# Last batch's tail: second value half split into two column quarters, gate pre-scaled on ScalarE, final residual shared between VectorE and GpSimd

A Trainium2 kernel in raw Bass, reviewed for correctness before it was run.

## The reference

~~~python
import numpy as np
import jax
import jax.numpy as jnp
def _softmax(x, axis=-1):
    return jax.nn.softmax(x, axis=axis)
def _gelu(x):
    return jax.nn.gelu(x, approximate=True)
def _silu(x):
    return jax.nn.silu(x)
def _sigmoid(x):
    return jax.nn.sigmoid(x)
def _layernorm(x, axis=-1, eps=1e-05):
    m = jnp.mean(x, axis=axis, keepdims=True)
    v = jnp.var(x, axis=axis, keepdims=True)
    return (x - m) / jnp.sqrt(v + eps)
def _scatter_add(tgt, idx, src, axis=0):
    return tgt.at[idx].add(src)
def _segment_sum(src, seg, n):
    return jax.ops.segment_sum(src, seg, n)
kernel_name = 'mk_adaln_d1_jaxref_r4_645181'
def setup_inputs(seed: int=0):
    np.random.seed(seed)
    _w = jnp.asarray
    def _L0_attn_setup():
        import jax, jax.numpy as jnp
        import numpy as np
        DT_MAX = 10.0
        RATE_EPS = 0.0001
        def _ssm_forward(x, W_in, W_state, W_dt, b_dt, A_log, W_C, D, W_out):
            B, L, d_model = x.shape
            ug = jnp.einsum('bld,ed->ble', x, W_in)
            u, gate = jnp.split(ug, 2, axis=-1)
            b_t = jnp.einsum('bld,nd->bln', u, W_state)
            dt_t = jnp.minimum(jax.nn.softplus(jnp.einsum('bld,nd->bln', u, W_dt) + b_dt), DT_MAX)
            rate = jax.nn.softplus(A_log) + RATE_EPS
            decay = jnp.clip(jnp.exp(-dt_t * rate), 0.0, 1.0)
            def step(h, inp):
                d_t, bt = inp
                h = d_t * h + (1.0 - d_t) * bt
                return (h, h)
            h0 = jnp.zeros((B, b_t.shape[-1]), x.dtype)
            xs = (jnp.swapaxes(decay, 0, 1), jnp.swapaxes(b_t, 0, 1))
            _, hs = jax.lax.scan(step, h0, xs)
            hs = jnp.swapaxes(hs, 0, 1)
            y = jnp.einsum('bln,dn->bld', hs, W_C)
            z = y * jax.nn.silu(gate) + x * D
            return jnp.einsum('bld,ed->ble', z, W_out)
        key = jax.random.key(seed)
        ks = jax.random.split(key, 8)
        B, L, D_MODEL, D_STATE = (4, 512, 256, 128)
        s = lambda fan_in: 1.0 / np.sqrt(fan_in)
        return {'x': jax.random.normal(ks[0], (B, L, D_MODEL), jnp.float32), 'W_in': jax.random.normal(ks[1], (2 * D_MODEL, D_MODEL), jnp.float32) * s(D_MODEL), 'W_state': jax.random.normal(ks[2], (D_STATE, D_MODEL), jnp.float32) * s(D_MODEL), 'W_dt': jax.random.normal(ks[3], (D_STATE, D_MODEL), jnp.float32) * s(D_MODEL), 'b_dt': jax.random.normal(ks[4], (D_STATE,), jnp.float32) * s(D_MODEL), 'A_log': jnp.zeros((D_STATE,), jnp.float32), 'W_C': jax.random.normal(ks[5], (D_MODEL, D_STATE), jnp.float32) * s(D_STATE), 'D': jnp.ones((D_MODEL,), jnp.float32), 'W_out': jax.random.normal(ks[6], (D_MODEL, D_MODEL), jnp.float32) * s(D_MODEL)}
    _L0_attn_in = _L0_attn_setup()
    def _L0_ffn_setup():
        import jax, jax.numpy as jnp
        import numpy as np
        DIM = 256
        def _reference_tuple_inner(x, W_r, W_k, W_v, mu_r, mu_k):
            B, T, C = x.shape
            x_prev = jnp.concatenate([jnp.zeros((B, 1, C), x.dtype), x[:, :-1, :]], axis=1)
            xr = mu_r * x + (1.0 - mu_r) * x_prev
            xk = mu_k * x + (1.0 - mu_k) * x_prev
            r = jax.nn.sigmoid(jnp.einsum('btc,dc->btd', xr, W_r))
            k = jnp.einsum('btc,dc->btd', xk, W_k)
            k_act = jnp.square(jax.nn.relu(k))
            out = r * jnp.einsum('btc,dc->btd', k_act, W_v)
            new_state = x[:, -1, :]
            return (out, new_state)
        key = jax.random.key(seed)
        ks = jax.random.split(key, 6)
        B, T, C = (8, 512, DIM)
        x = jax.random.normal(ks[0], (B, T, C), dtype=jnp.float32)
        s = 1.0 / np.sqrt(C)
        W_r = jax.random.uniform(ks[1], (C, C), jnp.float32, -s, s)
        W_k = jax.random.uniform(ks[2], (C, C), jnp.float32, -s, s)
        W_v = jax.random.uniform(ks[3], (C, C), jnp.float32, -s, s)
        mu_r = jax.random.uniform(ks[4], (C,), jnp.float32)
        mu_k = jax.random.uniform(ks[5], (C,), jnp.float32)
        return {'x': x, 'W_r': W_r, 'W_k': W_k, 'W_v': W_v, 'mu_r': mu_r, 'mu_k': mu_k}
    _L0_ffn_in = _L0_ffn_setup()
    _L0_c = _w((lambda *s: np.random.randn(*s).astype(np.float32) * 0.05)(16, 256))
    _L0_wmod = _w((lambda *s: np.random.randn(*s).astype(np.float32) * 0.05)(256, 6 * 256) * 256 ** (-0.5))
    _d = {'L0_attn_x': _L0_attn_in['x'], 'L0_attn_W_in': _L0_attn_in['W_in'], 'L0_attn_W_state': _L0_attn_in['W_state'], 'L0_attn_W_dt': _L0_attn_in['W_dt'], 'L0_attn_b_dt': _L0_attn_in['b_dt'], 'L0_attn_A_log': _L0_attn_in['A_log'], 'L0_attn_W_C': _L0_attn_in['W_C'], 'L0_attn_D': _L0_attn_in['D'], 'L0_attn_W_out': _L0_attn_in['W_out'], 'L0_ffn_W_r': _L0_ffn_in['W_r'], 'L0_ffn_W_k': _L0_ffn_in['W_k'], 'L0_ffn_W_v': _L0_ffn_in['W_v'], 'L0_ffn_mu_r': _L0_ffn_in['mu_r'], 'L0_ffn_mu_k': _L0_ffn_in['mu_k'], 'L0_c': _L0_c, 'L0_wmod': _L0_wmod}
    _x0 = _d['L0_attn_x']
    _d['L0_attn_x'] = jax.random.normal(jax.random.fold_in(jax.random.key(seed), 1), (16, 512, 256), dtype=_x0.dtype)
    del _x0
    return _d
def reference(L0_attn_x, L0_attn_W_in, L0_attn_W_state, L0_attn_W_dt, L0_attn_b_dt, L0_attn_A_log, L0_attn_W_C, L0_attn_D, L0_attn_W_out, L0_ffn_W_r, L0_ffn_W_k, L0_ffn_W_v, L0_ffn_mu_r, L0_ffn_mu_k, L0_c, L0_wmod):
    def _L0_attn_ref(x, W_in, W_state, W_dt, b_dt, A_log, W_C, D, W_out):
        import jax, jax.numpy as jnp
        import numpy as np
        DT_MAX = 10.0
        RATE_EPS = 0.0001
        def _ssm_forward(x, W_in, W_state, W_dt, b_dt, A_log, W_C, D, W_out):
            B, L, d_model = x.shape
            ug = jnp.einsum('bld,ed->ble', x, W_in)
            u, gate = jnp.split(ug, 2, axis=-1)
            b_t = jnp.einsum('bld,nd->bln', u, W_state)
            dt_t = jnp.minimum(jax.nn.softplus(jnp.einsum('bld,nd->bln', u, W_dt) + b_dt), DT_MAX)
            rate = jax.nn.softplus(A_log) + RATE_EPS
            decay = jnp.clip(jnp.exp(-dt_t * rate), 0.0, 1.0)
            def step(h, inp):
                d_t, bt = inp
                h = d_t * h + (1.0 - d_t) * bt
                return (h, h)
            h0 = jnp.zeros((B, b_t.shape[-1]), x.dtype)
            xs = (jnp.swapaxes(decay, 0, 1), jnp.swapaxes(b_t, 0, 1))
            _, hs = jax.lax.scan(step, h0, xs)
            hs = jnp.swapaxes(hs, 0, 1)
            y = jnp.einsum('bln,dn->bld', hs, W_C)
            z = y * jax.nn.silu(gate) + x * D
            return jnp.einsum('bld,ed->ble', z, W_out)
        return _ssm_forward(x, W_in, W_state, W_dt, b_dt, A_log, W_C, D, W_out)
    def _L0_ffn_ref(x, W_r, W_k, W_v, mu_r, mu_k):
        import jax, jax.numpy as jnp
        import numpy as np
        DIM = 256
        def _reference_tuple_inner(x, W_r, W_k, W_v, mu_r, mu_k):
            B, T, C = x.shape
            x_prev = jnp.concatenate([jnp.zeros((B, 1, C), x.dtype), x[:, :-1, :]], axis=1)
            xr = mu_r * x + (1.0 - mu_r) * x_prev
            xk = mu_k * x + (1.0 - mu_k) * x_prev
            r = jax.nn.sigmoid(jnp.einsum('btc,dc->btd', xr, W_r))
            k = jnp.einsum('btc,dc->btd', xk, W_k)
            k_act = jnp.square(jax.nn.relu(k))
            out = r * jnp.einsum('btc,dc->btd', k_act, W_v)
            new_state = x[:, -1, :]
            return (out, new_state)
        return _reference_tuple_inner(x, W_r, W_k, W_v, mu_r, mu_k)[0]
    x = L0_attn_x
    mod = (_silu(L0_c) @ L0_wmod).reshape(L0_c.shape[0], 6, 1, -1)
    sa, ca, ga, sb, cb, gb = (mod[:, 0], mod[:, 1], mod[:, 2], mod[:, 3], mod[:, 4], mod[:, 5])
    ga = (2 * (ga >= 0) - 1) * jnp.maximum(jnp.abs(ga), 0.25)
    gb = (2 * (gb >= 0) - 1) * jnp.maximum(jnp.abs(gb), 0.25)
    h = _layernorm(x, axis=-1) * (1 + ca) + sa
    x = x + ga * _L0_attn_ref(h, L0_attn_W_in, L0_attn_W_state, L0_attn_W_dt, L0_attn_b_dt, L0_attn_A_log, L0_attn_W_C, L0_attn_D, L0_attn_W_out)
    h = _layernorm(x, axis=-1) * (1 + cb) + sb
    x = x + gb * _L0_ffn_ref(h, L0_ffn_W_r, L0_ffn_W_k, L0_ffn_W_v, L0_ffn_mu_r, L0_ffn_mu_k)
    return x
_drawn_inputs = setup_inputs
def setup_inputs(seed=0):
    import zlib
    import numpy as np
    out = dict(_drawn_inputs(seed))
    spreads = {'L0_attn_A_log': (0.0, 0.8), 'L0_attn_D': (1.0, 0.2)}
    factors = {'L0_attn_b_dt': 8.0,
     'L0_ffn_W_r': 8.0,
     'L0_ffn_W_k': 3.13,
     'L0_ffn_W_v': 2.869,
     'L0_ffn_mu_r': 8.0,
     'L0_ffn_mu_k': 5.186}
    for name, (base, spread) in spreads.items():
        noise = np.random.default_rng([zlib.crc32(name.encode()), seed]).standard_normal(out[name].shape)
        drawn = base * np.exp(spread * noise) if base else spread * noise
        out[name] = jnp.asarray(drawn.astype(out[name].dtype))
    for name, factor in factors.items():
        out[name] = (out[name] * factor).astype(out[name].dtype)
    return out
~~~

## The kernel before

This version passed the check below.

Parts that the change does not touch are left out, as marked.

~~~python
from contextlib import ExitStack
import numpy as np
import concourse.bass as bass
from concourse import mybir
F32 = mybir.dt.float32
F32R = mybir.dt.float32r
BF16 = mybir.dt.bfloat16
ALU = mybir.AluOpType
ACT = mybir.ActivationFunctionType
P = 128
EPS = 1e-5
RATE_EPS = 1e-4
DT_MAX = 10.0
GATE_MIN = 0.25
def before(eng, sem, count):
    if count > 0:
        eng.wait_ge(sem, count)
def adaln_block(nc, x_tok_d, x_ch_d, w_d, wmod_d, c_d, cols_d, ident_d, out_d):
    NB, T, C = x_tok_d.shape
    CH = C // P
    TT = T // P
    NS = P
    EXP_MAX = float(np.expm1(DT_MAX))
    with ExitStack() as ctx:
        def sb(name, shape, dt=F32):
            return ctx.enter_context(nc.sbuf_tensor(name, shape, dt))
        def sem(name):
            return ctx.enter_context(nc.semaphore(name))
# ... lines 29 to 34 left out
        IN_U, DT_STATE, GATE = 0, C, C + 2 * NS
        MIX_K, MIX_R, MIX_V, OUT = 0, C, 2 * C, 3 * C
# ... lines 37 to 59 left out
        KEY, REC = 0, 1
# ... lines 61 to 67 left out
        shift1 = sb("shift1", [P, 2, TT])
        xn1 = sb("xn1", [P, TT, C])
        stats2 = sb("stats2", [P, 2, TT, 6])
        mv2 = sb("mv2", [P, 2, 5, TT])
        rstd2 = sb("rstd2", [P, 2, TT])
        xn2 = sb("xn2", [P, TT, C])
        shift2 = sb("shift2", [P, TT])
        neg_mean2 = sb("neg_mean2", [P, TT])
        h = sb("h", [P, 2, CH, T])
        h_hi = sb("h_hi", [P, CH, T], F32R)
        h_lo = sb("h_lo", [P, CH, T], F32R)
        dt = sb("dt", [P, T])
        decay = sb("decay", [P, T])
        state = sb("state", [P, T])
        state_hi = sb("state_hi", [P, T], F32R)
        state_lo = sb("state_lo", [P, T], F32R)
        silu = sb("silu", [P, CH, T])
        z = sb("z", [P, CH, T])
        z_hi = sb("z_hi", [P, CH, T], F32R)
        z_lo = sb("z_lo", [P, CH, T], F32R)
        prev = sb("prev", [P, 2, CH, T + 1])
        xk = sb("xk", [P, CH, T])
        xk_hi = sb("xk_hi", [P, CH, T], F32R)
        xk_lo = sb("xk_lo", [P, CH, T], F32R)
        xr = sb("xr", [P, CH, T])
        xr_hi = sb("xr_hi", [P, CH, T], F32R)
        xr_lo = sb("xr_lo", [P, CH, T], F32R)
        k_act = sb("k_act", [P, CH, T])
        k_hi = sb("k_hi", [P, CH, T], F32R)
        k_lo = sb("k_lo", [P, CH, T], F32R)
        r_gate = sb("r_gate", [P, CH, T])
        x2 = wmod[:].rearrange("p a b -> p (a b)")[:, 0:2 * CH * T].rearrange("p (q c t) -> p q c t", q=2, c=CH)
        WHOLE, LAST = 2, NB - 1
        slot = [ctx.enter_context(nc.psum_tensor(f"slot{i}", [P, CH, T], F32)) for i in range(4)]
        ps_front, ps_y = slot[0], slot[0]
        ps_o, ps_r = slot[1], slot[1]
        ps_n = slot[2]
        def ps_h(k):
            return slot[1] if 0 < k <= WHOLE else slot[0]
        def ps_gate(k):
            return slot[3] if k <= WHOLE else slot[2]
        def ps_x1(k):
            return (slot[2] if k == 0 else slot[3] if k < LAST else slot[0])[:].rearrange("p a b -> p (a b)").rearrange("p (t c) -> p t c", t=TT)
        def ps_v(k):
            return slot[3] if k < LAST else slot[2]
        def ps_k(k):
            return slot[2] if k < LAST else slot[0]
        s_w, s_wgate, s_wl, s_wy = sem("w_in"), sem("w_gate_in"), sem("w_late_in"), sem("w_y_in")
        s_wmod, s_wmod2, s_cols, s_c, s_id = sem("wmod_first_in"), sem("wmod_rest_in"), sem("cols_in"), sem("c_in"), sem("ident_in")
        s_xt = sems("x_tok_in", 3)
        s_xc = sems("x_ch_in", 2)
        s_out = sems("x2_out", 2)
        zeros_ok, consts_ok, csilu_ok, front_ps, front_ok = sem("zeros_ok"), sem("consts_ok"), sem("csilu_ok"), sem("front_ps"), sem("front_ok")
        mod1_ps, mod1_ok, mod_ps, mod_ok, mod_step = sem("mod1_ps"), sem("mod1_ok"), sem("mod_ps"), sem("mod_ok"), sem("mod_step")
        rate_step, rate_exp, rate_ln, rate_ok = sem("rate_step"), sem("rate_exp"), sem("rate_ln"), sem("rate_ok")
        wsplit_hi, wsplit_lo = sem("wsplit_hi"), sem("wsplit_lo")
        wl_hi_ok, wl_lo_ok, wy_hi_ok, wy_lo_ok = sem("wl_hi_ok"), sem("wl_lo_ok"), sem("wy_hi_ok"), sem("wy_lo_ok")
        mix_step, mix_ok = sem("mix_step"), sem("mix_ok")
        t1_ps, dt_ps, b_ps, g_ps, y_ps, o_ps = sem("t1_ps"), sem("dt_ps"), sem("b_ps"), sem("g_ps"), sem("y_ps"), sem("o_ps")
        t2_ps, t3_half_ps, t3_ps, k_half_ps, k_ps, r_ps, v_half_ps, v_ps = sem("t2_ps"), sem("t3_half_ps"), sem("t3_ps"), sem("k_half_ps"), sem("k_ps"), sem("r_ps"), sem("v_half_ps"), sem("v_ps")
        xn1a_ok, h0_ok, h_ok, hhi_ok, e_ok, l_ok, decay_ok = sem("xn1a_ok"), sem("h0_ok"), sem("h_ok"), sem("hhi_ok"), sem("e_ok"), sem("l_ok"), sem("decay_ok")
        shi_ok, silu_ok, tanh_ok, khi_ok, relu_ok, kact_ok = sem("shi_ok"), sem("silu_ok"), sem("tanh_ok"), sem("khi_ok"), sem("relu_ok"), sem("kact_ok")
        zhi_ok, prev_ok, xkhi_ok, xrhi_ok = sems("zhi_ok"), sems("prev_ok"), sems("xkhi_ok"), sems("xrhi_ok")
        st1_ok, mv1_ok, xn1b_ok = sem("st1_ok"), sem("mv1_ok"), sem("xn1b_ok")
        st2_ok, halves2_ok, spread2_ok, mv2_ok = sem("st2_ok"), sem("halves2_ok"), sem("spread2_ok"), sem("mv2_ok")
        xn2a_ok, xn2b_ok = sem("xn2a_ok"), sem("xn2b_ok")
        shift2_ok, half_k_ok = sem("shift2_ok"), sems("half_k_ok")
        half_relu_ok = sems("half_relu_ok")
        khi_half_ok = sems("khi_half_ok")
        clip_ok, drive_ok, state_ok, yg_ok, rv_ok = sem("clip_ok"), sem("drive_ok"), sem("state_ok"), sem("yg_ok"), sem("rv_ok")
        z_ok, x1_ok, xk_ok, xr_ok, x2_ok = sems("z_ok"), sems("x1_ok"), sems("xk_ok"), sems("xr_ok"), sems("x2_ok")
        spread1_ok, slo_ok, rstd1_ok, shift1_ok, rstd2_ok, first_ok = sem("spread1_ok"), sem("slo_ok"), sem("rstd1_ok"), sem("shift1_ok"), sem("rstd2_ok"), sem("first_ok")
        hlo_ok, zlo_ok, xklo_ok, xrlo_ok, klo_ok = sems("hlo_ok"), sems("zlo_ok"), sems("xklo_ok"), sems("xrlo_ok"), sems("klo_ok")
        def col(j):
            return cols[:, j:j + 1]
        def mod_at(j, k):
            return mod[:, j, k:k + 1]
        def live(k):
            return 0 <= k < NB
        STEPS = range(3, NB + 4)
        def split(k):
# ... lines 149 to 151 left out
        def _(sp):
            def load_tokens(k):
                sp.dma_start(x_tok[:, k % 3], x_tok_d[k].rearrange("(t p) c -> p t c", p=P)).then_inc(s_xt[k % 3], 16)
            def load_channels(k):
                sp.dma_start(x_ch[:, k % 2], x_ch_d[k].rearrange("(c p) t -> p c t", p=P)).then_inc(s_xc[k % 2], 16)
            load_tokens(0)
            w_early_d = w_d[:, 0:CH * 3 * C].rearrange("p (c n) -> p c n", c=CH)
            sp.dma_start(w_early[:, :, 0:GATE], w_early_d[:, :, 0:GATE]).then_inc(s_w, 16)
            wmod_cols = wmod_d.rearrange("(c p) n -> p c n", p=P)
            sp.dma_start(wmod[:, :, 0:2 * C], wmod_cols[:, :, 0:2 * C]).then_inc(s_wmod, 16)
            sp.dma_start(w_early[:, :, GATE:], w_early_d[:, :, GATE:]).then_inc(s_wgate, 16)
            load_tokens(1)
            sp.dma_start(w_y, w_d[:, CH * 7 * C:]).then_inc(s_wy, 16)
            sp.dma_start(wmod[:, :, 2 * C:], wmod_cols[:, :, 2 * C:]).then_inc(s_wmod2, 16)
            load_tokens(2)
            sp.dma_start(w_in[:, CH * 3 * C:CH * 7 * C], w_d[:, CH * 3 * C:CH * 7 * C]).then_inc(s_wl, 16)
            load_channels(0)
            load_channels(1)
            for s in range(0, NB + 4):
                a, b, d = s, s - 1, s - 3
                if live(a + 3) and live(a):
                    sp.wait_ge(xn1a_ok, a + 1)
                    sp.wait_ge(xn1b_ok, a + 1)
                    load_tokens(a + 3)
                if live(d):
                    if d < NB - 1:
                        sp.wait_ge(x2_ok[1], d + 1)
                        sp.wait_ge(x2_ok[0], d + 1)
                        sp.dma_start(out_d[d].rearrange("(c p) t -> p c t", p=P), x2[:, d % 2]).then_inc(s_out[d % 2], 16)
                    else:
                        for c in (0, 1):
                            sp.wait_ge(x2_ok[c], d + 1)
                            sp.dma_start(out_d[d, c * P:(c + 1) * P], x2[:, d % 2, c]).then_inc(s_out[d % 2], 16)
                if live(b) and live(b + 2):
                    sp.wait_ge(x1_ok[0], b + 1)
                    sp.wait_ge(x1_ok[1], b + 1)
                    load_channels(b + 2)
            sp.wait_ge(s_out[0], 16 * (NB // 2))
            sp.wait_ge(s_out[1], 16 * (NB // 2 + 1))
        @block.tensor
        def _(pe):
            def half(outs, w, at, x, c, first=False, last=False):
                for d, out in enumerate(outs):
                    ins = nc.tensor.matmul(out, w[:, c, at + d * P:at + (d + 1) * P], x[:, c, :], start=first, stop=last)
                return ins
            def to_channels(out, x, tiles=range(TT)):
                for c in range(CH):
                    for t in tiles:
                        last = nc.tensor.transpose(out[:, c, t * P:(t + 1) * P], x[:, t, c * P:(c + 1) * P], ident[:])
                return last
            def modulation(first, n, out):
                for j in range(n):
                    for c in range(CH):
                        last = nc.tensor.matmul(out[:, j * NB:(j + 1) * NB], wmod[:, c, (first + j) * P:(first + j + 1) * P],
                                                c_silu[:, c * NB:(c + 1) * NB], start=(c == 0), stop=(c == CH - 1))
                return last
            def keep_warm(out, n):
# ... lines 209 to 285 left out
            pe.wait_ge(csilu_ok, 1)
            modulation(0, 4, slot[2][:, 0, :]).then_inc(mod1_ps, 1)
            pe.wait_ge(s_id, 16)
            first_norm(0)
# ... lines 290 to 333 left out
            for s in STEPS:
                a, b, c, d = s, s - 1, s - 2, s - 3
                if d == LAST:
# ... lines 337 to 339 left out
                    for j in range(CH):
                        for i in range(CH):
                            pe.wait_ge(xk_ok[i], d + 1)
                            last = half([k_out[j]], w_late, MIX_K + j * P, xk, i, first=(i == 0), last=(i == CH - 1))
                        last.then_inc(k_half_ps if j == 0 else k_ps, 1)
                    pe.wait_ge(klo_ok[0], d)
                    half(v_out(d - 1), wl_hi, MIX_V, k_lo, 0)
                    pe.wait_ge(klo_ok[1], d)
                    half(v_out(d - 1), wl_hi, MIX_V, k_lo, 1, last=True).then_inc(v_ps, 1)
                elif live(d):
                    if d == 0:
# ... lines 351 to 366 left out
                if split(c):
                    pe.wait_ge(zlo_ok[1], c - WHOLE + 1)
                    half(o_out, wl_hi, OUT, z_lo, 1, last=True).then_inc(o_ps, 1)
                if live(b) and b > WHOLE:
                    pe.wait_ge(hhi_ok, b)
# ... lines 372 to 381 left out
                if live(d) and d < LAST:
                    pe.wait_ge(xklo_ok[1], d + 1)
                    half(k_out, wl_hi, MIX_K, xk_lo, 1, last=True).then_inc(k_ps, 1)
                if live(b) and b > WHOLE:
                    pe.wait_ge(hlo_ok[0], b)
# ... lines 387 to 391 left out
                if live(d):
                    pe.wait_ge(xrhi_ok[0], d + 1)
                    if not live(c):
                        pe.wait_ge(tanh_ok, d)
                    half(r_out, wl_hi, MIX_R, xr_hi, 0, first=True)
                    half(r_out, wl_lo, MIX_R, xr_hi, 0)
# ... lines 398 to 427 left out
                if live(c) and c < LAST:
                    pe.wait_ge(xn2a_ok, c + 1)
                    if live(b):
                        pe.wait_ge(silu_ok, b + 1)
                        if b == WHOLE:
                            pe.wait_ge(relu_ok, d + 1)
                    else:
                        pe.wait_ge(relu_ok, d + 1)
                    to_channels(ps_n, xn2, range(0, TT // 2))
                if live(d):
                    pe.wait_ge(xrlo_ok[1], d + 1)
                    half(r_out, wl_hi, MIX_R, xr_lo, 1, last=True).then_inc(r_ps, 1)
                if live(c) and c < LAST:
                    pe.wait_ge(xn2b_ok, c + 1)
                    to_channels(ps_n, xn2, range(TT // 2, TT)).then_inc(t3_ps, 1)
                if d == LAST:
                    for done in xr_ok:
                        pe.wait_ge(done, d + 1)
                    for j in range(CH):
                        for i in range(CH):
                            pe.wait_ge(khi_half_ok[i], 1)
                            half([v_out(d)[j]], wl_hi, MIX_V + j * P, k_hi, i, first=(i == 0))
                            half([v_out(d)[j]], wl_lo, MIX_V + j * P, k_hi, i)
                        for i in range(CH):
                            pe.wait_ge(klo_ok[i], d + 1)
                            last = half([v_out(d)[j]], wl_hi, MIX_V + j * P, k_lo, i, last=(i == CH - 1))
                        last.then_inc(v_half_ps if j == 0 else v_ps, 1)
                elif live(d):
                    pe.wait_ge(khi_ok, d + 1)
                    if c == LAST:
                        pe.wait_ge(x2_ok[0], d)
                        pe.wait_ge(x2_ok[1], d)
                    for i in range(CH):
                        half(v_out(d), wl_hi, MIX_V, k_hi, i, first=(i == 0))
                        half(v_out(d), wl_lo, MIX_V, k_hi, i)
                        if c == LAST and i == 0:
                            pe.wait_ge(relu_ok, d + 1)
                            pe.wait_ge(xn2a_ok, c + 1)
                            pe.wait_ge(xn2b_ok, c + 1)
                            for j in range(CH):
                                for t in range(TT):
                                    last = nc.tensor.transpose(ps_n[:, j, t * P:(t + 1) * P], xn2[:, t, j * P:(j + 1) * P], ident[:])
                                last.then_inc(t3_half_ps if j == 0 else t3_ps, 1)
                if live(a):
                    first_norm(a)
# ... lines 473 to 486 left out
                if live(d) and d < LAST - 1:
                    pe.wait_ge(klo_ok[1], d + 1)
                    half(v_out(d), wl_hi, MIX_V, k_lo, 1, last=True).then_inc(v_ps, 1)
                if split(b):
                    pe.wait_ge(zhi_ok[1], b - WHOLE + 1)
# ... lines 492 to 497 left out
        def _(act):
# ... lines 499 to 504 left out
            act.wait_ge(rate_step, 2)
            nc.scalar.activation(rate[:, 1:2], rate[:, 0:1], ACT.Exp, scale=-1.0).then_inc(rate_exp, 1)
            act.wait_ge(rate_exp, 1)
            nc.scalar.activation(rate[:, 2:3], rate[:, 1:2], ACT.Ln, bias=1.0).then_inc(rate_ln, 1)
            def gate(k):
                act.wait_ge(r_ps, k + 1)
                before(act, rv_ok, k)
                nc.scalar.activation(r_gate[:], ps_r[:], ACT.Tanh, scale=0.5).then_inc(tanh_ok, 1)
            def ln1_apply(k):
                act.wait_ge(shift1_ok, k + 1)
# ... lines 515 to 528 left out
            def exponential(k):
                act.wait_ge(dt_ps, k + 1)
                nc.scalar.activation(dt[:], ps_front[:, 0, :], ACT.Exp, bias=col(B_DT)).then_inc(e_ok, 1)
            def decays(k):
                act.wait_ge(clip_ok, k + 1)
                nc.scalar.activation(dt[:], dt[:], ACT.Ln, bias=1.0).then_inc(l_ok, 1)
                act.wait_ge(l_ok, k + 1)
                before(act, state_ok, k)
                if k == 0:
                    act.wait_ge(rate_ok, 1)
                nc.scalar.activation(decay[:], dt[:], ACT.Exp, scale=rate[:, 0:1]).then_inc(decay_ok, 1)
            def rounded_xk(k, i):
                act.wait_ge(xk_ok[i], k + 1)
# ... lines 542 to 559 left out
            for at in (MIX_K, MIX_R):
                nc.scalar.copy(wl_hi[:, :, at:at + C], w_late[:, :, at:at + C]).then_inc(wl_hi_ok, 1)
            act.wait_ge(t1_ps, 2)
            modulated(1, 0)
# ... lines 564 to 570 left out
            for at in (MIX_V, OUT):
                nc.scalar.copy(wl_hi[:, :, at:at + C], w_late[:, :, at:at + C]).then_inc(wl_hi_ok, 1)
            act.wait_ge(s_wy, 16)
            nc.scalar.copy(wy_hi[:], w_y).then_inc(wy_hi_ok, 1)
# ... lines 575 to 593 left out
            for s in STEPS:
# ... lines 595 to 637 left out
                if live(d):
# ... lines 639 to 644 left out
                    if d < LAST:
                        nc.scalar.activation(k_hi[:], k_act[:], ACT.Square).then_inc(khi_ok, 1)
                    else:
                        for i in range(CH):
                            act.wait_ge(k_half_ps if i == 0 else k_ps, 1 if i == 0 else d + 1)
                            nc.scalar.activation(k_act[:, i], ps_k(d)[:, i], ACT.Relu).then_inc(half_relu_ok[i], 1)
                            act.wait_ge(half_relu_ok[i], 1)
                            nc.scalar.activation(k_hi[:, i], k_act[:, i], ACT.Square).then_inc(khi_half_ok[i], 1)
                            nc.scalar.activation(k_act[:, i], k_act[:, i], ACT.Square).then_inc(half_k_ok[i], 1)
                if live(b):
                    if b > WHOLE:
                        gate_silu(b)
                if c == LAST:
                    act.wait_ge(shift2_ok, 1)
                    act.wait_ge(t3_ps, c)
                    for t in range(TT // 2, TT):
                        last = nc.scalar.activation(xn2[:, t, :], ps_x1(c)[:, t, :], ACT.Identity, bias=shift2[:, t:t + 1], scale=rstd2[:, c % 2, t:t + 1])
                    last.then_inc(xn2b_ok, 1)
                if live(d) and d < LAST:
                    nc.scalar.activation(k_act[:], k_act[:], ACT.Square).then_inc(kact_ok, 1)
                if live(d) and c < LAST or d == LAST:
                    gate(d)
                if live(c) and c < LAST:
                    act.wait_ge(t3_ps, c + 1)
                    before(act, xk_ok[0], c)
                    previous(KEY, 0, c)
                    before(act, xr_ok[0], c)
                    previous(REC, 0, c).then_inc(prev_ok[0], 1)
                if split(b):
                    act.wait_ge(z_ok[0], b + 1)
                    before(act, o_ps, b)
                    nc.scalar.copy(z_hi[:, 0], z[:, 0]).then_inc(zhi_ok[0], 1)
                if live(c) and c < LAST:
                    before(act, xr_ok[1], c)
                    previous(REC, 1, c)
                    before(act, xk_ok[1], c)
                    previous(KEY, 1, c).then_inc(prev_ok[1], 1)
                if c == LAST:
                    act.wait_ge(t3_half_ps, 1)
                    act.wait_ge(xk_ok[0], c)
                    previous(KEY, 0, c).then_inc(prev_ok[0], 1)
# ... lines 686 to 696 left out
        def _(dve):
# ... lines 698 to 705 left out
            def mean_variance(st, mv, st_ok, halves_ok, spread_ok, mv_ok, k):
                dve.wait_ge(st_ok, k + 1)
                nc.vector.tensor_tensor(mv[:, 2, :], st[:, :, 1], st[:, :, 4], ALU.subtract)
                nc.vector.scalar_tensor_tensor(mv[:, 3, :], st[:, :, 2], EPS * C, st[:, :, 5], ALU.add, ALU.add).then_inc(halves_ok, 1)
                dve.wait_ge(halves_ok, k + 1)
                nc.vector.scalar_tensor_tensor(mv[:, 0, :], mv[:, 2, :], -0.5, st[:, :, 1], ALU.mult, ALU.add)
                if k == LAST:
                    nc.vector.scalar_tensor_tensor(neg_mean2[:], mv[:, 2, :], 0.5, st[:, :, 1], ALU.mult, ALU.subtract)
                nc.vector.scalar_tensor_tensor(mv[:, 4, :], mv[:, 2, :], 0.25, mv[:, 2, :], ALU.mult, ALU.mult).then_inc(spread_ok, 1)
                dve.wait_ge(spread_ok, k + 1)
                nc.vector.scalar_tensor_tensor(mv[:, 1, :], mv[:, 3, :], 1.0 / C, mv[:, 4, :], ALU.mult, ALU.add).then_inc(mv_ok, 1)
            def ln1_stats(k):
                dve.wait_ge(s_xt[k % 3], 16 * (k // 3 + 1))
# ... lines 719 to 735 left out
            def rest_of_modulation():
# ... lines 737 to 743 left out
                nc.vector.scalar_tensor_tensor(mod[:, GATE1:GATE1 + CH, :], gate_sgn[:, 0:CH], -1.0, gate_abs[:, 0:CH], ALU.add, ALU.mult)
                nc.vector.scalar_tensor_tensor(mod[:, GATE2:GATE2 + CH, :], gate_sgn[:, 6:6 + CH], -1.0, gate_abs[:, 6:6 + CH], ALU.add, ALU.mult).then_inc(mod_ok, 1)
                for mix, mu in ((KEY, MU_K), (REC, MU_R)):
                    for i in range(CH):
# ... lines 748 to 751 left out
                last.then_inc(mix_ok, 1)
            def residual(k, i):
                nc.vector.scalar_tensor_tensor(x2[:, k % 2, i], ps_v(k)[:, i], mod_at(GATE2 + i, k), x1[:, k % 3, i, :], ALU.mult, ALU.add).then_inc(x2_ok[i], 1)
            def after_attention(k):
                dve.wait_ge(o_ps, k + 1)
                dve.wait_ge(s_xc[k % 2], 16 * (k // 2 + 1))
                for i in (1, 0):
                    before(dve, x2_ok[i], k - 2)
                    nc.vector.scalar_tensor_tensor(x1[:, k % 3, i, :], ps_o[:, i, :], mod_at(GATE1 + i, k), x_ch[:, k % 2, i, :], ALU.mult, ALU.add).then_inc(x1_ok[i], 1)
            def mixed(x, mix, i, k, done):
                nc.vector.scalar_tensor_tensor(x[:, i, :], ps_n[:, i, :], mix_now[:, mix, i, k:k + 1], prev[:, mix, i, 0:T], ALU.mult, ALU.add).then_inc(done, 1)
            def clipped(k):
                dve.wait_ge(e_ok, k + 1)
                nc.vector.tensor_scalar(dt[:], dt[:], EXP_MAX, None, ALU.min).then_inc(clip_ok, 1)
            def driven(k):
                dve.wait_ge(decay_ok, k + 1)
                dve.wait_ge(b_ps, k + 1)
                nc.vector.scalar_tensor_tensor(ps_front[:, 1, :], decay[:], 1.0, ps_front[:, 1, :], ALU.subtract, ALU.mult).then_inc(drive_ok, 1)
            def scanned(k):
                dve.wait_ge(drive_ok, k + 1)
                if split(k - 1):
                    dve.wait_ge(slo_ok, k - WHOLE)
                else:
                    before(dve, y_ps, k)
                nc.vector.tensor_tensor_scan(state[:], decay[:], ps_front[:, 1, :], 0.0, ALU.mult, ALU.subtract).then_inc(state_ok, 1)
            def gated(k):
                dve.wait_ge(y_ps, k + 1)
# ... lines 779 to 782 left out
                for i in range(CH):
                    if split(k - 1):
                        dve.wait_ge(zlo_ok[i], k - WHOLE)
                    else:
                        before(dve, o_ps, k)
                    nc.vector.scalar_tensor_tensor(z[:, i, :], h[:, k % 2, i, :], col(D0 + i), ps_y[:, i, :], ALU.mult, ALU.add).then_inc(z_ok[i], 1)
            def after_transpose(k):
                dve.wait_ge(t2_ps, k + 1)
# ... lines 791 to 816 left out
            dve.wait_ge(s_cols, 16)
            nc.vector.tensor_scalar(rate[:, 1:2], col(A_LOG), -1.0, None, ALU.mult).then_inc(rate_step, 1)
            dve.wait_ge(rate_step, 1)
            nc.vector.tensor_tensor(rate[:, 0:1], rate[:, 1:2], col(A_LOG), ALU.max).then_inc(rate_step, 1)
            ln1_apply(0)
            dve.wait_ge(front_ps, 1)
            nc.vector.tensor_copy(w_front[:], slot[1][:, :, 0:2 * NS]).then_inc(front_ok, 1)
            dve.wait_ge(mod1_ps, 1)
            chained(mod_step, nc.vector.tensor_copy(mod[:, 0:4, :], slot[2][:, 0, 0:4 * NB].rearrange("p (j b) -> p j b", b=NB)))
            nc.vector.tensor_scalar(mod[:, 2:4, :], mod[:, 2:4, :], 1.0, None, ALU.add).then_inc(mod1_ok, 1)
            dve.wait_ge(front_ok, 1)
            nc.vector.tensor_copy(wf_hi[:, :, 0:2 * NS], w_front[:])
# ... lines 829 to 833 left out
            dve.wait_ge(rate_ln, 1)
            nc.vector.tensor_scalar(rate[:, 0:1], col(A_LOG), 0.0, RATE_EPS, ALU.max, ALU.add).then_inc(rate_step, 1)
            dve.wait_ge(rate_step, 3)
            nc.vector.tensor_tensor(rate[:, 0:1], rate[:, 0:1], rate[:, 2:3], ALU.add).then_inc(rate_step, 1)
            dve.wait_ge(rate_step, 4)
            nc.vector.tensor_scalar(rate[:, 0:1], rate[:, 0:1], -1.0, None, ALU.mult).then_inc(rate_ok, 1)
            ln1_stats(1)
            clipped(0)
# ... lines 842 to 872 left out
            for s in STEPS:
                a, b, c, d = s, s - 1, s - 2, s - 3
                if live(b) and b > WHOLE:
                    scanned(b)
                if live(c):
                    normalised(c)
                if live(b):
                    gated(b)
                if live(c) and c < LAST:
                    mixing(c, 0)
                    mixing(c, 1)
                if c == LAST:
                    mixing_last(c)
                if live(a + 2):
                    ln1_stats(a + 2)
                if d == LAST:
                    for i in (1,):
                        dve.wait_ge(half_k_ok[i], 1)
                        dve.wait_ge(khi_half_ok[i], 1)
                        dve.wait_ge(v_ps, d)
                        nc.vector.tensor_tensor(k_lo[:, i], k_act[:, i], k_hi[:, i].bitcast(F32), ALU.subtract).then_inc(klo_ok[i], 1)
                    dve.wait_ge(tanh_ok, d + 1)
                    dve.wait_ge(s_out[d % 2], 16 * (d // 2))
                    for i, v_done in ((0, v_half_ps), (1, v_ps)):
                        dve.wait_ge(v_done, 1 if i == 0 else d + 1)
                        nc.vector.scalar_tensor_tensor(ps_v(d)[:, i], r_gate[:, i], 1.0, ps_v(d)[:, i], ALU.add, ALU.mult).then_inc(rv_ok, 1)
                        dve.wait_ge(rv_ok, d + 1 + i)
                        residual(d, i)
                elif live(d):
                    dve.wait_ge(v_ps, d + 1)
                    dve.wait_ge(tanh_ok, d + 1)
                    nc.vector.scalar_tensor_tensor(ps_v(d)[:], r_gate[:], 1.0, ps_v(d)[:], ALU.add, ALU.mult).then_inc(rv_ok, 1)
                if live(a + 2):
                    ln1_mean_variance(a + 2)
                if b == LAST:
                    after_attention(b)
                if live(d) and d < LAST:
                    dve.wait_ge(rv_ok, d + 1)
                    before(dve, s_out[d % 2], 16 * (d // 2))
                    for i in range(CH):
                        residual(d, i)
                if live(b) and b < LAST:
                    after_attention(b)
                if live(a + 1):
                    ln1_apply(a + 1)
                if live(a):
# ... lines 919 to 924 left out
        def _(pool):
            def low_part(lo, x, hi, there, used, done, k):
                pool.wait_ge(there, k + 1)
                before(pool, used, k)
                nc.gpsimd.tensor_tensor(lo, x, hi.bitcast(F32), ALU.subtract).then_inc(done, 1)
            def ln1_scale(k):
                pool.wait_ge(mv1_ok, k + 1)
                before(pool, xn1a_ok, k - 1)
                before(pool, xn1b_ok, k - 1)
                nc.gpsimd.tensor_scalar(spread1[:, k % 2, 0, :], mv1[:, k % 2, :, 0], -1.0, None, ALU.mult)
                nc.gpsimd.tensor_scalar(spread1[:, k % 2, 1, :], mv1[:, k % 2, :, 1], EPS, None, ALU.add).then_inc(spread1_ok, 1)
                pool.wait_ge(spread1_ok, k + 1)
                nc.gpsimd.tensor_tensor(rstd1[:, k % 2], spread1[:, k % 2, 1, :], half_neg[:], ALU.pow).then_inc(rstd1_ok, 1)
                pool.wait_ge(rstd1_ok, k + 1)
                nc.gpsimd.tensor_tensor(shift1[:, k % 2], spread1[:, k % 2, 0, :], rstd1[:, k % 2], ALU.mult).then_inc(shift1_ok, 1)
            def weight_low_part(n, at):
                pool.wait_ge(wl_hi_ok, n)
                nc.gpsimd.tensor_tensor(wl_lo[:, :, at:at + C], w_late[:, :, at:at + C], wl_hi[:, :, at:at + C].bitcast(F32), ALU.subtract).then_inc(wl_lo_ok, 1)
            nc.gpsimd.memset(zeros[:], 0.0).then_inc(zeros_ok, 1)
            pool.wait_ge(consts_ok, 1)
            def second_scale(k):
                pool.wait_ge(mv2_ok, k + 1)
                before(pool, xn2a_ok, k - 1)
                before(pool, xn2b_ok, k - 1)
                nc.gpsimd.tensor_tensor(rstd2[:, k % 2], mv2[:, k % 2, 1, :], half_neg[:], ALU.pow).then_inc(rstd2_ok, 1)
                if k == LAST:
                    pool.wait_ge(rstd2_ok, k + 1)
                    nc.gpsimd.tensor_tensor(shift2[:], neg_mean2[:], rstd2[:, k % 2], ALU.mult).then_inc(shift2_ok, 1)
                if k == 0:
                    pool.wait_ge(mix_ok, 1)
                for x_done in (*xk_ok, *xr_ok):
                    before(pool, x_done, k)
                nc.gpsimd.tensor_copy(prev[:, :, :, 0], mix_first[:, :, :, k]).then_inc(first_ok, 1)
            def low_state(k):
                pool.wait_ge(shi_ok, k - WHOLE + 1)
                pool.wait_ge(y_ps, k)
                nc.gpsimd.tensor_tensor(state_lo[:], state[:], state_hi[:].bitcast(F32), ALU.subtract).then_inc(slo_ok, 1)
            def low_h(k):
                for i in range(CH):
                    pool.wait_ge(hhi_ok, k)
                    pool.wait_ge(g_ps, k)
                    nc.gpsimd.tensor_tensor(h_lo[:, i], h[:, k % 2, i], h_hi[:, i].bitcast(F32), ALU.subtract).then_inc(hlo_ok[i], 1)
            ln1_scale(0)
            ln1_scale(1)
# ... lines 969 to 975 left out
            weight_low_part(4, OUT)
            pool.wait_ge(wy_hi_ok, 1)
            nc.gpsimd.tensor_tensor(wy_lo[:], w_y, wy_hi[:].bitcast(F32), ALU.subtract).then_inc(wy_lo_ok, 1)
            for s in STEPS:
                a, b, c, d = s, s - 1, s - 2, s - 3
# ... lines 981 to 989 left out
                if c == LAST:
                    low_part(xr_lo[:, 1], xr[:, 1], xr_hi[:, 1], xrhi_ok[1], r_ps, xrlo_ok[1], d)
                if live(c):
                    second_scale(c)
                if live(d) and c != LAST:
                    low_part(xr_lo[:, 1], xr[:, 1], xr_hi[:, 1], xrhi_ok[1], r_ps, xrlo_ok[1], d)
                if split(b) and b > WHOLE:
                    low_state(b)
                if live(a + 1):
                    ln1_scale(a + 1)
                if d == LAST:
                    pool.wait_ge(half_k_ok[0], 1)
                    pool.wait_ge(khi_half_ok[0], 1)
                    pool.wait_ge(v_ps, d)
                    nc.gpsimd.tensor_tensor(k_lo[:, 0], k_act[:, 0], k_hi[:, 0].bitcast(F32), ALU.subtract).then_inc(klo_ok[0], 1)
                elif live(d):
                    for i in range(CH):
                        low_part(k_lo[:, i], k_act[:, i], k_hi[:, i], kact_ok, v_ps, klo_ok[i], d)
                if split(b):
                    for i in range(CH):
                        pool.wait_ge(zhi_ok[i], b - WHOLE + 1)
                        pool.wait_ge(o_ps, b)
                        nc.gpsimd.tensor_tensor(z_lo[:, i], z[:, i], z_hi[:, i].bitcast(F32), ALU.subtract).then_inc(zlo_ok[i], 1)
def kernel(**inputs):
    import concourse.bacc as bacc
    from concourse.bass_utils import run_bass_kernel_spmd
    a = {name.replace("L0_", "").replace("attn_", "").replace("ffn_", ""): np.asarray(v) for name, v in inputs.items()}
    C = a["x"].shape[2]
    def halves(w):
        return w.reshape(-1, P, w.shape[1]).transpose(1, 0, 2).reshape(P, -1)
    x = np.ascontiguousarray(a["x"])
    arrays = {
        "x_tok": x,
        "x_ch": np.ascontiguousarray(x.transpose(0, 2, 1)),
        "weights": np.ascontiguousarray(np.concatenate([
            halves(np.concatenate([a["W_in"][:C], a["W_dt"].T, a["W_state"].T, a["W_in"][C:].T], axis=1)),
            halves(np.concatenate([a["W_k"].T, a["W_r"].T, a["W_v"].T, a["W_out"].T], axis=1)),
# ... lines 1027 to 1036 left out
    aps = [nc.dram_tensor(name, v.shape, F32, kind="ExternalInput").ap() for name, v in arrays.items()]
    out = nc.dram_tensor("x2_out", arrays["x_ch_in"].shape, F32, kind="ExternalOutput").ap()
# ... lines 1039 to 1042 left out
~~~

## The change

The tail of the last batch is shortened so that the final multiply, add and store overlap with the last matmuls. Channel half 1 of the value product is computed in two 256-column pieces held in different PSUM banks (`v_end`), so VectorE can finish one piece while TensorE fills the other. ScalarE folds the output gate into `(1 + tanh)` ahead of time in `r_last`, which leaves one multiply and one add per piece. GpSimd adds the residual of channel half 0 from the SBUF tile `rv`, and the store goes out as three DMAs.

~~~diff
--- before.py
+++ after.py
@@ -82,8 +82,10 @@
         state_hi = sb("state_hi", [P, T], F32R)
         state_lo = sb("state_lo", [P, T], F32R)
         silu = sb("silu", [P, CH, T])
         z = sb("z", [P, CH, T])
+        rv = sb("rv", [P, T])
+        r_last = sb("r_last", [P, CH, T])
         z_hi = sb("z_hi", [P, CH, T], F32R)
         z_lo = sb("z_lo", [P, CH, T], F32R)
         prev = sb("prev", [P, 2, CH, T + 1])
         xk = sb("xk", [P, CH, T])
@@ -111,8 +113,10 @@
         def ps_v(k):
             return slot[3] if k < LAST else slot[2]
         def ps_k(k):
             return slot[2] if k < LAST else slot[0]
+        quarter = [slice(0, T // 2), slice(T // 2, T)]
+        v_end = [slot[2][:, 1, 0:T // 2], slot[1][:, 1, T // 2:]]
         s_w, s_wgate, s_wl, s_wy = sem("w_in"), sem("w_gate_in"), sem("w_late_in"), sem("w_y_in")
         s_wmod, s_wmod2, s_cols, s_c, s_id = sem("wmod_first_in"), sem("wmod_rest_in"), sem("cols_in"), sem("c_in"), sem("ident_in")
         s_xt = sems("x_tok_in", 3)
         s_xc = sems("x_ch_in", 2)
@@ -126,8 +130,9 @@
         t1_ps, dt_ps, b_ps, g_ps, y_ps, o_ps = sem("t1_ps"), sem("dt_ps"), sem("b_ps"), sem("g_ps"), sem("y_ps"), sem("o_ps")
         t2_ps, t3_half_ps, t3_ps, k_half_ps, k_ps, r_ps, v_half_ps, v_ps = sem("t2_ps"), sem("t3_half_ps"), sem("t3_ps"), sem("k_half_ps"), sem("k_ps"), sem("r_ps"), sem("v_half_ps"), sem("v_ps")
         xn1a_ok, h0_ok, h_ok, hhi_ok, e_ok, l_ok, decay_ok = sem("xn1a_ok"), sem("h0_ok"), sem("h_ok"), sem("hhi_ok"), sem("e_ok"), sem("l_ok"), sem("decay_ok")
         shi_ok, silu_ok, tanh_ok, khi_ok, relu_ok, kact_ok = sem("shi_ok"), sem("silu_ok"), sem("tanh_ok"), sem("khi_ok"), sem("relu_ok"), sem("kact_ok")
+        scaled_ok = sem("scaled_ok")
         zhi_ok, prev_ok, xkhi_ok, xrhi_ok = sems("zhi_ok"), sems("prev_ok"), sems("xkhi_ok"), sems("xrhi_ok")
         st1_ok, mv1_ok, xn1b_ok = sem("st1_ok"), sem("mv1_ok"), sem("xn1b_ok")
         st2_ok, halves2_ok, spread2_ok, mv2_ok = sem("st2_ok"), sem("halves2_ok"), sem("spread2_ok"), sem("mv2_ok")
         xn2a_ok, xn2b_ok = sem("xn2a_ok"), sem("xn2b_ok")
@@ -178,17 +183,20 @@
                         sp.wait_ge(x2_ok[1], d + 1)
                         sp.wait_ge(x2_ok[0], d + 1)
                         sp.dma_start(out_d[d].rearrange("(c p) t -> p c t", p=P), x2[:, d % 2]).then_inc(s_out[d % 2], 16)
                     else:
-                        for c in (0, 1):
-                            sp.wait_ge(x2_ok[c], d + 1)
-                            sp.dma_start(out_d[d, c * P:(c + 1) * P], x2[:, d % 2, c]).then_inc(s_out[d % 2], 16)
+                        sp.wait_ge(x2_ok[1], d + 1)
+                        sp.dma_start(out_d[d, P:, quarter[0]], x2[:, d % 2, 1, quarter[0]]).then_inc(s_out[d % 2], 16)
+                        sp.wait_ge(x2_ok[0], d + 1)
+                        sp.dma_start(out_d[d, :P], x2[:, d % 2, 0]).then_inc(s_out[d % 2], 16)
+                        sp.wait_ge(x2_ok[1], d + 2)
+                        sp.dma_start(out_d[d, P:, quarter[1]], x2[:, d % 2, 1, quarter[1]]).then_inc(s_out[d % 2], 16)
                 if live(b) and live(b + 2):
                     sp.wait_ge(x1_ok[0], b + 1)
                     sp.wait_ge(x1_ok[1], b + 1)
                     load_channels(b + 2)
             sp.wait_ge(s_out[0], 16 * (NB // 2))
-            sp.wait_ge(s_out[1], 16 * (NB // 2 + 1))
+            sp.wait_ge(s_out[1], 16 * (NB // 2 + 2))
         @block.tensor
         def _(pe):
             def half(outs, w, at, x, c, first=False, last=False):
                 for d, out in enumerate(outs):
@@ -442,17 +450,27 @@
                     to_channels(ps_n, xn2, range(TT // 2, TT)).then_inc(t3_ps, 1)
                 if d == LAST:
                     for done in xr_ok:
                         pe.wait_ge(done, d + 1)
-                    for j in range(CH):
+                    for j in (0,):
                         for i in range(CH):
                             pe.wait_ge(khi_half_ok[i], 1)
                             half([v_out(d)[j]], wl_hi, MIX_V + j * P, k_hi, i, first=(i == 0))
                             half([v_out(d)[j]], wl_lo, MIX_V + j * P, k_hi, i)
                         for i in range(CH):
                             pe.wait_ge(klo_ok[i], d + 1)
                             last = half([v_out(d)[j]], wl_hi, MIX_V + j * P, k_lo, i, last=(i == CH - 1))
-                        last.then_inc(v_half_ps if j == 0 else v_ps, 1)
+                        last.then_inc(v_half_ps, 1)
+                    pe.wait_ge(x2_ok[0], d)
+                    pe.wait_ge(x2_ok[1], d)
+                    for q in range(2):
+                        at = MIX_V + P
+                        for i in range(CH):
+                            nc.tensor.matmul(v_end[q], wl_hi[:, i, at:at + P], k_hi[:, i, quarter[q]], start=(i == 0), stop=False)
+                            nc.tensor.matmul(v_end[q], wl_lo[:, i, at:at + P], k_hi[:, i, quarter[q]], start=False, stop=False)
+                        for i in range(CH):
+                            last = nc.tensor.matmul(v_end[q], wl_hi[:, i, at:at + P], k_lo[:, i, quarter[q]], start=False, stop=(i == CH - 1))
+                        last.then_inc(v_ps, 1)
                 elif live(d):
                     pe.wait_ge(khi_ok, d + 1)
                     if c == LAST:
                         pe.wait_ge(x2_ok[0], d)
@@ -661,10 +679,16 @@
                         last = nc.scalar.activation(xn2[:, t, :], ps_x1(c)[:, t, :], ACT.Identity, bias=shift2[:, t:t + 1], scale=rstd2[:, c % 2, t:t + 1])
                     last.then_inc(xn2b_ok, 1)
                 if live(d) and d < LAST:
                     nc.scalar.activation(k_act[:], k_act[:], ACT.Square).then_inc(kact_ok, 1)
-                if live(d) and c < LAST or d == LAST:
+                if live(d) and c < LAST:
                     gate(d)
+                if d == LAST:
+                    act.wait_ge(r_ps, d + 1)
+                    for i in range(CH):
+                        nc.scalar.activation(r_gate[:, i], ps_r[:, i], ACT.Tanh, scale=0.5).then_inc(tanh_ok, 1)
+                        act.wait_ge(tanh_ok, d + 1 + i)
+                        nc.scalar.activation(r_last[:, i], r_gate[:, i], ACT.Identity, bias=mod_at(GATE2 + i, d), scale=mod_at(GATE2 + i, d)).then_inc(scaled_ok, 1)
                 if live(c) and c < LAST:
                     act.wait_ge(t3_ps, c + 1)
                     before(act, xk_ok[0], c)
                     previous(KEY, 0, c)
@@ -890,15 +914,18 @@
                         dve.wait_ge(half_k_ok[i], 1)
                         dve.wait_ge(khi_half_ok[i], 1)
                         dve.wait_ge(v_ps, d)
                         nc.vector.tensor_tensor(k_lo[:, i], k_act[:, i], k_hi[:, i].bitcast(F32), ALU.subtract).then_inc(klo_ok[i], 1)
-                    dve.wait_ge(tanh_ok, d + 1)
+                    dve.wait_ge(scaled_ok, 1)
                     dve.wait_ge(s_out[d % 2], 16 * (d // 2))
-                    for i, v_done in ((0, v_half_ps), (1, v_ps)):
-                        dve.wait_ge(v_done, 1 if i == 0 else d + 1)
-                        nc.vector.scalar_tensor_tensor(ps_v(d)[:, i], r_gate[:, i], 1.0, ps_v(d)[:, i], ALU.add, ALU.mult).then_inc(rv_ok, 1)
-                        dve.wait_ge(rv_ok, d + 1 + i)
-                        residual(d, i)
+                    dve.wait_ge(v_half_ps, 1)
+                    nc.vector.tensor_tensor(rv[:], r_last[:, 0], ps_v(d)[:, 0], ALU.mult).then_inc(rv_ok, 1)
+                    dve.wait_ge(scaled_ok, 2)
+                    for q in range(2):
+                        dve.wait_ge(v_ps, d + 1 + q)
+                        nc.vector.tensor_tensor(v_end[q], r_last[:, 1, quarter[q]], v_end[q], ALU.mult).then_inc(rv_ok, 1)
+                        dve.wait_ge(rv_ok, d + 2 + q)
+                        nc.vector.tensor_tensor(x2[:, d % 2, 1, quarter[q]], x1[:, d % 3, 1, quarter[q]], v_end[q], ALU.add).then_inc(x2_ok[1], 1)
                 elif live(d):
                     dve.wait_ge(v_ps, d + 1)
                     dve.wait_ge(tanh_ok, d + 1)
                     nc.vector.scalar_tensor_tensor(ps_v(d)[:], r_gate[:], 1.0, ps_v(d)[:], ALU.add, ALU.mult).then_inc(rv_ok, 1)
@@ -1004,8 +1031,12 @@
                     nc.gpsimd.tensor_tensor(k_lo[:, 0], k_act[:, 0], k_hi[:, 0].bitcast(F32), ALU.subtract).then_inc(klo_ok[0], 1)
                 elif live(d):
                     for i in range(CH):
                         low_part(k_lo[:, i], k_act[:, i], k_hi[:, i], kact_ok, v_ps, klo_ok[i], d)
+                if d == LAST:
+                    pool.wait_ge(rv_ok, d + 1)
+                    pool.wait_ge(s_out[d % 2], 16 * (d // 2))
+                    nc.gpsimd.tensor_tensor(x2[:, d % 2, 0], rv[:], x1[:, d % 3, 0, :], ALU.add).then_inc(x2_ok[0], 1)
                 if split(b):
                     for i in range(CH):
                         pool.wait_ge(zhi_ok[i], b - WHOLE + 1)
                         pool.wait_ge(o_ps, b)
~~~

## The check

The check is the build for the chip, then a run in the instruction-level simulator with its race detector on. The run must end, and the outputs must be finite and agree with the reference within bounds. The ways it can end:

A. it passes
B. a data race: two accesses to the same memory (SBUF, PSUM or DRAM) that nothing orders, a PSUM bank conflict among them
C. a semaphore race: a wait that different increments can meet, or an increment or clear that is not ordered with a wait and can change what the wait sees
D. deadlock or hang: instructions wait on each other for ever, whether the build finds the cycle, the simulator stops, or the run times out
E. NaN or inf turns up in an output or on the way
F. wrong values: finite, but they differ from the reference by more than the check allows
G. a read of memory that was never written or still holds another tile's data, or an access out of bounds
H. the build refuses the kernel: no space, an operand or instruction that the hardware rules do not allow, or a check of the builder such as low-precision accumulation
I. the chip stops the program with an error

## The review, before the run

Numbers used: NB = 16, LAST = 15, T = 512, CH = 2. Each `slot[i][:, c]` is 512 fp32, exactly one PSUM bank. The new code runs at s = 18, where only d is live.

**PSUM, `v_end[1]` (highest risk).** `v_end` ends with `slot[1][:, 1, T // 2:]`, and `ps_o, ps_r = slot[1], slot[1]`. That bank therefore holds the receptance product of batch 15 until ScalarE has run `nc.scalar.activation(r_gate[:, i], ps_r[:, i], ACT.Tanh, scale=0.5)` for i = 1. TensorE must not start q = 1 before then, which would need a wait for `tanh_ok` at d + 2 = 17.

TensorE's waits between `r_ps` and q = 1 are these:
- `xr_ok` at 16, from VectorE's mixing.
- `khi_half_ok[i]` at 1, from ScalarE but ahead of the tanh in its program.
- `klo_ok[i]` at 16, from GpSimd and VectorE, which depend on `half_k_ok`, `khi_half_ok` and `v_ps`, again ahead of the tanh.
- `x2_ok[0]` and `x2_ok[1]` at d = 15, from `residual(14)`.

None follows the last tanh. The `x2_ok` waits order reads of `ps_v(14)`, which is `slot[3]`. They would protect a `v_end[1]` placed in `slot[3]` and say nothing about `slot[1]`.

Time does not save it either. After `r_ps`, ScalarE runs a tanh, a dependent Identity with two pointer operands, then the second tanh. By the Trainium skill's ScalarE page (ScalarE: Activation LUTs) that is about 0.6 + 0.8 + 0.6 = 2.0 µs. TensorE reaches q = 1 after six 512-column and six 256-column matmuls, about 1.9 µs if each column takes one warm cycle. The write can land during the read, in one bank on all partitions. The skill's PSUM page calls that a collision.

**SBUF, `r_gate`.** The old `gate(k)` had `before(act, rv_ok, k)`. The inlined LAST version waits only for `r_ps`. VectorE's product for batch 14 reads all of `r_gate` after `v_ps` reaches 15. TensorE raises that at s = 18, just before the r matmuls. No visible wait leads from that read to the new tanh write. Some ScalarE and TensorE lines are omitted, so this is a second, less certain race.

**`slot[2]`.** Both halves are free once `xk_ok` and `xr_ok` reach 16. Half 0 and `v_end[0]` lie in different banks, and VectorE touches `v_end[0]` only after `v_ps` 16. Safe.

**Counts.**
- `v_ps`: 15, then 16 and 17; VectorE waits d+1+q. Safe.
- `rv_ok`: 16, 17, 18; GpSimd waits for 16 and VectorE for 17 and 18. Safe.
- `scaled_ok`: 1 and 2, matched.
- `x2_ok[1]`: 16 and 17, as SP waits. `x2_ok[0]`: the 16th comes from GpSimd after `rv_ok` 16, hence after VectorE's 15th. Safe.
- `s_out[1]`: seven earlier stores plus three = 10, matching `16 * (NB // 2 + 2)`. Reuse of the x2 slot waits for 112 on VectorE and on GpSimd. Safe.

**Deadlock.** What the q loop needs from VectorE, batch 15's mixing, batch 14's residual and `klo_ok[1]` among it, VectorE issues before its new waits. No cycle.

**Operands.** Each `tensor_tensor` on VectorE has one PSUM input. GpSimd reads only `rv` and `x1`, both SBUF. The store slices are plain. `rv` and `r_last` add 6 KiB per partition, to an estimated total just under 200 KiB against about 208 usable.

**Numerics.** Identity with scale and bias both `GATE2` gives gate·(1 + tanh), as before. `r_last`, `rv` and both `v_end` pieces are written before they are read.

Least trust: the choice of `slot[1]` in `v_end`, with no wait on `tanh_ok` ahead of q = 1.

A 5%, B 87%, C 2%, D 1%, E 0.5%, F 2%, G 0.5%, H 2%, I 0%.
Forecast: B.

## The result

The version failed with a data race.

~~~text
RaceCondition: Single-core race (core 0)
WRITE(r_gate) without proper synchronization with prior op READ(r_gate) which is DVE instruction #631, but this WRITE is only synchronized with DVE instructions through #630.
Prior Instruction I-4657 : DVE TensorScalarPtr wait:S[tanh_ok]>=15 out=[dt.float32@slot3_set:[[1024, 128], [1, 1024]]] in=[dt.float32@r_gate_set:[[1024, 128], [1, 1024]], 1, dt.float32@slot3_set:[[1024, 128], [1, 1024]]] op0=AluOpType.add reverse0=False op1=AluOpType.mult reverse1=False apply_transpose=False is_tensor_scalar_addr=False is_scalar_tensor_tensor=True is_tensor_tensor_scan=False negate_second_output=False  update:S[rv_ok]++1
Current Instruction I-3418 : ACT Activation wait:S[r_ps]>=16 out=[dt.float32@r_gate_set:[[1024, 128], [1, 512]]] in=[dt.float32@slot1_set:[[1024, 128], [1, 512]], 0, 0.5, 0] func=ActivationFunctionType.Tanh  update:S[tanh_ok]++1
~~~

## The repair

A later version passed the same check. Against the failing version:

~~~diff
--- before.py
+++ after.py
@@ -109,19 +109,19 @@
         def ps_gate(k):
             return slot[3] if k <= WHOLE else slot[2]
         def ps_x1(k):
             return (slot[2] if k == 0 else slot[3] if k < LAST else slot[0])[:].rearrange("p a b -> p (a b)").rearrange("p (t c) -> p t c", t=TT)
         def ps_v(k):
             return slot[3] if k < LAST else slot[2]
         def ps_k(k):
             return slot[2] if k < LAST else slot[0]
         quarter = [slice(0, T // 2), slice(T // 2, T)]
-        v_end = [slot[2][:, 1, 0:T // 2], slot[1][:, 1, T // 2:]]
+        v_end = [ps_v(LAST)[:, 1, 0:T // 2], ps_v(LAST - 1)[:, 1, T // 2:]]
         s_w, s_wgate, s_wl, s_wy = sem("w_in"), sem("w_gate_in"), sem("w_late_in"), sem("w_y_in")
         s_wmod, s_wmod2, s_cols, s_c, s_id = sem("wmod_first_in"), sem("wmod_rest_in"), sem("cols_in"), sem("c_in"), sem("ident_in")
         s_xt = sems("x_tok_in", 3)
         s_xc = sems("x_ch_in", 2)
         s_out = sems("x2_out", 2)
         zeros_ok, consts_ok, csilu_ok, front_ps, front_ok = sem("zeros_ok"), sem("consts_ok"), sem("csilu_ok"), sem("front_ps"), sem("front_ok")
         mod1_ps, mod1_ok, mod_ps, mod_ok, mod_step = sem("mod1_ps"), sem("mod1_ok"), sem("mod_ps"), sem("mod_ok"), sem("mod_step")
         rate_step, rate_exp, rate_ln, rate_ok = sem("rate_step"), sem("rate_exp"), sem("rate_ln"), sem("rate_ok")
         wsplit_hi, wsplit_lo = sem("wsplit_hi"), sem("wsplit_lo")
@@ -678,18 +678,19 @@
                     for t in range(TT // 2, TT):
                         last = nc.scalar.activation(xn2[:, t, :], ps_x1(c)[:, t, :], ACT.Identity, bias=shift2[:, t:t + 1], scale=rstd2[:, c % 2, t:t + 1])
                     last.then_inc(xn2b_ok, 1)
                 if live(d) and d < LAST:
                     nc.scalar.activation(k_act[:], k_act[:], ACT.Square).then_inc(kact_ok, 1)
                 if live(d) and c < LAST:
                     gate(d)
                 if d == LAST:
                     act.wait_ge(r_ps, d + 1)
+                    before(act, rv_ok, d)
                     for i in range(CH):
                         nc.scalar.activation(r_gate[:, i], ps_r[:, i], ACT.Tanh, scale=0.5).then_inc(tanh_ok, 1)
                         act.wait_ge(tanh_ok, d + 1 + i)
                         nc.scalar.activation(r_last[:, i], r_gate[:, i], ACT.Identity, bias=mod_at(GATE2 + i, d), scale=mod_at(GATE2 + i, d)).then_inc(scaled_ok, 1)
                 if live(c) and c < LAST:
                     act.wait_ge(t3_ps, c + 1)
                     before(act, xk_ok[0], c)
                     previous(KEY, 0, c)
                     before(act, xr_ok[0], c)
~~~

## Which parts matter

Each of these was run through the same check:

- only the part of the repair at lines 118 to 118 (from `v_end = [slot[2][:, 1, 0:T // 2], slot[1][:, 1, T // 2:]]`) of the failing version: failed with a data race, as before
- only the part of the repair at lines 687 to 687 (from `for i in range(CH):`) of the failing version: failed with a data race ("PsumBankConflict: PSUM bank conflict (core 0): PE WRITE(slot1) and the earlier Activation READ(slot1) both use PSUM bank 3, partitions 0-31, and nothing orders them: the earlier instruction is Activation instruction #390 and engine PE is only synchronized with Activation instructions through #387. Two engines may not access one 2048-byte PSUM bank within the same 32-partition quadrant at the same time, reads included and whether or not their bytes overlap (here partitions 0-127 on Activation and 0-127 on PE): the bank is one single-ported RAM per partiti")

## Why

The change left two pairs of accesses unordered, both around ScalarE's tanh for batch 15. The tool named one, and the runs of parts show the other.

**The reported race, on `r_gate`.** The helper `gate(k)` holds two waits: `act.wait_ge(r_ps, k + 1)` and `before(act, rv_ok, k)`. The change stops calling it for the last batch and writes the tanh out in halves. Only the first wait was carried over, as `act.wait_ge(r_ps, d + 1)`.

The dropped wait covered the previous reader of `r_gate`. That reader is VectorE's multiply of the whole tile for d = 14, at s = 17. It waits for `tanh_ok` at d + 1 = 15, which matches the tool's `wait:S[tanh_ok]>=15`. It raises `rv_ok` to 15. The writer waits for `r_ps` at 16 and writes 512 columns, so it is the i = 0 tanh of d = 15.

`r_ps` at 16 does not imply that the multiply is done. The receptance matmuls need `xr` of batch 15, which VectorE produces in `mixing_last(15)` at s = 17. In VectorE's code the d = 14 multiply comes directly after that call, since `ln1_stats(19)` is not live. The chain through `r_ps` thus reaches VectorE's work up to that multiply but not the multiply itself. This fits "only synchronized with DVE instructions through #630" against a read at #631. The body of `mixing_last` is left out, so naming #630 as its last instruction is an inference.

**The second fault, on `slot[1]`.** `v_end[1]` was `slot[1][:, 1, T // 2:]`, in the bank that holds `ps_r[:, 1]`. TensorE's waits between `r_ps` and the q = 1 matmuls are `xr_ok`, `khi_half_ok`, `klo_ok` and `x2_ok` at 15. None follows the second tanh.

With the `rv_ok` wait restored alone, the run stopped with a PSUM bank conflict: PE is synchronized with Activation through #387 and the read is #390. In ScalarE's code the last instruction that `klo_ok` covers is the Square of `k_act[:, 1]`. The next three are tanh 0, Identity 0 and tanh 1, and tanh 1 is the one that reads the second half of `slot[1]`. The count agrees.

**The repair.** `before(act, rv_ok, d)` waits for `rv_ok` at 15, the increment of the multiply itself. That is a real cure of the first race and the same order that `gate` gave.

Moving `v_end[1]` to `ps_v(LAST - 1)`, which is `slot[3]`, cures the second. The last VectorE reads of that slot are in `residual(14)`, and the existing lines `pe.wait_ge(x2_ok[0], d)` and `pe.wait_ge(x2_ok[1], d)` already order them before the q loop. The first element, `ps_v(LAST)[:, 1, 0:T // 2]`, is still `slot[2]`, so its rewording changes nothing.

Both parts are needed. The `v_end` part alone failed "with a data race, as before". The wait alone failed on the bank. Together they passed.

The three stores, the `s_out` count, `scaled_ok`, `r_last`, `rv` and the GpSimd add are unchanged in the passing version and have no part in the failure.

The evidence does not settle whether a wait on `tanh_ok` at 17 ahead of q = 1, with `slot[1]` kept, would also pass: not run. The full report of the run with only the `v_end` part is not printed.

## On a chip

Nothing in the code orders either pair, so harm on a chip depends on timing, and no run above measures it: an early tanh would mix batch 15's gate into batch 14's product and give wrong values. For the `slot[1]` overlap, the Trainium skill's page "PSUM — Partial Sum Buffer" says that a TensorE write meeting a ScalarE read in one bank and quadrant raises `PSUM_COLLISION`, with status 1004 and mostly wrong data for the reader.

## The review in hindsight

The forecast of B was right, and both faults were found. The deciding step was to list TensorE's waits before q = 1 and observe that "None follows the last tanh". The run with only the `rv_ok` wait restored confirms it. The review also noted that `x2_ok` would protect a `v_end[1]` placed in `slot[3]`, which is what the repair does.

The race that the tool reported is the one ranked second: "a second, less certain race". The review held back because some ScalarE and TensorE lines are omitted. The printed lines allowed a firmer statement. `gate` carried `before(act, rv_ok, k)` for this very purpose, the inlined copy lacks it, and VectorE's code puts the d = 14 multiply after `mixing_last(15)`, the visible VectorE source behind `r_ps` at 16. That made it at least as strong a candidate for the first report.

## What to carry to other kernels

When a helper is written out by hand to split its work into pieces, copy every wait it held: the wait for its input need not cover the last reader of the tile it overwrites. When an output moves to another PSUM bank, find the last access to that bank on every engine and the wait that follows it, because waits already in place may guard a different bank. After one race is mended, check again, since the first report here hid a second fault.
